# A change to a kernel

A Trainium2 kernel in Tile. Each change is traced through the code before it is run; then its result is given, and at the end why.

## The inputs

The reference program's inputs, by name, type and shape:

~~~text
L0_attn_x: float32 [4, 512, 128]
L0_attn_Wq: float32 [128, 128]
L0_attn_Wk: float32 [128, 128]
L0_attn_Wv: float32 [128, 128]
L0_attn_Wp: float32 [128, 128]
L0_attn_bp: float32 [128]
L0_attn_conv_w: float32 [128, 3]
L0_attn_conv_b: float32 [128]
L0_ffn_Wqkv: float32 [6, 128, 3072]
L0_ffn_q_scale: float32 [6, 64]
L0_ffn_k_scale: float32 [6, 64]
L0_ffn_Wo: float32 [6, 1024, 128]
L0_ffn_ln_g: float32 [6, 128]
L0_ffn_ln_b: float32 [6, 128]
L0_ffn_W1: float32 [6, 128, 682]
L0_ffn_b1: float32 [6, 682]
L0_ffn_W2: float32 [6, 341, 128]
L0_ffn_b2: float32 [6, 128]
L1_attn_Wq: float32 [128, 128]
L1_attn_Wk: float32 [128, 128]
L1_attn_Wv: float32 [128, 128]
L1_attn_Wo: float32 [128, 128]
L1_attn_alibi_slopes: float32 [16]
L1_attn_power: float32 [1]
L1_ffn_w_gate: int32 [384, 128]
L1_ffn_w_up: int32 [384, 128]
L1_ffn_w_down: int32 [128, 384]
~~~

## The kernel

This version passes the check below. Parts that the changes do not touch are left out, as marked.

~~~python
from contextlib import ExitStack
import concourse.bass as bass
import concourse.tile as tile
from concourse import mybir
from concourse.masks import make_identity
from concourse._compat import with_exitstack
F32 = mybir.dt.float32
I32 = mybir.dt.int32
BF16 = mybir.dt.bfloat16
AF = mybir.ActivationFunctionType
ALU = mybir.AluOpType
AX = mybir.AxisListType
PSUM = bass.MemoryType.PSUM
P = 128
NB, S, D = 4, 512, 128
DEPTH = 6
H0, DH0 = 16, 64
INNER = H0 * DH0
DIN = int(D * 4 * 2 / 3)
HCH = ((0, 128), (128, 128), (256, DIN - 256))
WIN = 32
KW = 2 * WIN
H1, DH1 = 16, 8
VA = DH1 + 1
HID = 384
@with_exitstack
def sandwich(ctx: ExitStack, tc: tile.TileContext, a: dict, out: bass.AP):
    nc = tc.nc
    const = ctx.enter_context(tc.tile_pool(name="const", bufs=1))
    stream = ctx.enter_context(tc.tile_pool(name="stream", bufs=1))
    ident = const.tile([P, P], F32, name="ident")
    make_identity(nc, ident)
    mean_w = const.tile([P, P], F32, name="mean_w")
    nc.vector.memset(mean_w, 1.0 / D)
    eps = const.tile([P, 1], F32, name="eps")
    nc.vector.memset(eps, 1e-5)
    def load(pool, name, src, dtype=F32, **kw):
        t = pool.tile(list(src.shape), dtype, name=name, **kw)
        nc.sync.dma_start(out=t, in_=src)
        return t
    cent = load(const, "cent", a["cent"])
    x = [stream.tile([P, S], F32, name=f"x{b}") for b in range(NB)]
    for b in range(NB):
        nc.sync.dma_start(out=x[b], in_=a["x"][:, b * S : (b + 1) * S])
    SETS = {
# ... lines 46 to 48 left out
    NOSYNC = mybir.DependencyInfo(mybir.DependencyClass.NoSync, mybir.DependencyReason.DATA)
    phase = {"set": None, "load": None, "used": [], "kept": False}
    def table_act(out, in_, func, **kw):
        if SETS[func] != phase["set"]:
            load_set = nc.scalar.preload_act_table_set(SETS[func])
            for name in () if phase["kept"] else phase["used"]:
                tc.add_manual_dep(load_set.ins, name, NOSYNC, reason="table phase")
            phase.update(set=SETS[func], load=load_set.ins.name, used=[])
        done = nc.scalar.activation(out, in_, func, **kw)
        if not phase["kept"]:
            tc.add_manual_dep(done.ins, phase["load"], NOSYNC, reason="table phase")
        phase["used"].append(done.ins.name)
    def layernorm(work, mm, src, tag="ln_xc"):
        pm = mm.tile([P, S], F32, tag="mm", name="ln_pm")
        nc.tensor.matmul(pm, lhsT=mean_w, rhs=src, start=True, stop=True)
        xc = work.tile([P, S], F32, tag=tag, name="ln_xc")
        nc.vector.tensor_tensor(xc, src, pm, ALU.subtract)
        sd = work.tile([P, S], F32, tag="ln_sd", name="ln_sd")
        nc.scalar.activation(sd, xc, AF.Square)
        pv = mm.tile([P, S], F32, tag="mm", name="ln_pv")
        nc.tensor.matmul(pv, lhsT=mean_w, rhs=sd, start=True, stop=True)
        table_act(sd, pv, AF.Ln, bias=eps)
        table_act(sd, sd, AF.Exp, scale=-0.5)
        return xc, sd
    def add_normed(work, mm, xb, y, tag="ln_xc"):
        xc, r = layernorm(work, mm, y, tag)
        nc.vector.tensor_tensor(xc, xc, r, ALU.mult)
        nc.gpsimd.tensor_tensor(xb, xb, xc, ALU.add)
    stack = ctx.enter_context(ExitStack())
    cp = stack.enter_context(tc.tile_pool(name="f0c", bufs=1))
    wp = stack.enter_context(tc.tile_pool(name="f0w", bufs=2))
    ws = {}
    def loaded(i, n, src, **kw):
        ws[i][n] = load(wp, f"{n}_{i}", src, tag=n, **kw)
    def load_qkv(i, hf, n):
        if n == 0:
            ws.setdefault(i, {})["qkv", hf] = wp.tile(
                [P, 3 * S], F32, tag=f"wqkv{hf}", name=f"wqkv{hf}_{i}"
            )
        at = slice(n * S, (n + 1) * S)
        nc.sync.dma_start(out=ws[i]["qkv", hf][:, at], in_=a["f0_wqkv"][i, hf][:, at])
    def rotary(i, n):
        tab = ws[i][f"tab{n}"]
        nc.gpsimd.tensor_tensor(
            tab, tab, ws[i]["qks"][:, n].unsqueeze(1).unsqueeze(1).to_broadcast([P, 4, 2, DH0]),
            ALU.mult,
        )
    halves = (
        (slice(0, 64), slice(WIN, WIN + S)), (slice(64, P), slice(WIN + 1, WIN + S + 1))
    )
    cur = slice(WIN, WIN + S)
    z = [cp.tile([P, WIN + S + 1], F32, name=f"z{b}") for b in range(NB)]
    with tc.tile_pool(name="a0w", bufs=1) as awp, tc.tile_pool(name="a0", bufs=4) as work, \
            tc.tile_pool(name="a0mm", bufs=8, space=PSUM) as mm:
        wq = load(awp, "wq", a["a0_wq"])
        wkv = load(awp, "wkv", a["a0_wkv"])
        par = load(awp, "par", a["a0_par"])
# ... lines 106 to 119 left out
        mask = cp.tile([P, 2, 4 * KW], BF16, name="mask")
        nc.gpsimd.tensor_copy(mask, mask_f)
        identb = cp.tile([P, P], BF16, name="identb")
        nc.gpsimd.tensor_copy(identb, ident)
        mean_c = cp.tile([P, 1], F32, name="mean_c")
        nc.gpsimd.memset(mean_c, 1.0 / D)
        mhalf = cp.tile([P, 4], F32, name="mhalf")
# ... lines 127 to 129 left out
        def bank():
            return mm.tile([P, S], F32, tag="mm", name="pm")
        def tile_of(n, tag=None):
            return work.tile([P, S], F32, tag=tag or n, name=n)
        def spread(pc):
            sd = tile_of("sd")
            nc.scalar.activation(sd, pc, AF.Square)
            yield
            pv = bank()
            nc.tensor.matmul(pv, lhsT=mean_w, rhs=sd, start=True, stop=True)
            table_act(sd, pv, AF.Ln, bias=eps)
            table_act(sd, sd, AF.Exp, scale=-0.5)
            yield
            return sd
        def linear(b):
# ... lines 145 to 163 left out
            qT, kt = tile_of("qT"), work.tile([P, 4, D], F32, name="kt")
            eq, ek = tile_of("eq"), work.tile([P, 4, D], F32, name="ek")
            nc.vector.tensor_scalar_min(eq, pq, 0.0)
            table_act(eq, eq, AF.Exp)
            vt = work.tile([P, 4, D + 1], F32, name="vt")
# ... lines 169 to 175 left out
            for h, pk in enumerate(pkv):
# ... lines 177 to 179 left out
                )
            nc.vector.scalar_tensor_tensor(qT, pq, 0.0, eq, ALU.max, ALU.add)
            loc = tile_of("loc")
            nc.scalar.activation(loc, xn, AF.Identity, bias=cb, scale=cw[:, 1:2])
            yield
            pst = bank()
# ... lines 186 to 190 left out
            kv = work.tile([P, D], F32, name="kv")
            nc.vector.tensor_tensor(kv, headmask, pst[:, 0:D], ALU.mult)
            ks = work.tile([P, D], F32, name="ks")
            nc.vector.tensor_scalar(ks, headmask, pst[:, D : D + 1], None, ALU.mult)
            yield
            pden = bank()
            nc.tensor.matmul(pden, lhsT=ks, rhs=qT, start=True, stop=True)
            pnum = bank()
            nc.tensor.matmul(pnum, lhsT=kv, rhs=qT, start=True, stop=True)
            den = tile_of("den", "eq")
            nc.vector.tensor_scalar_max(den, pden, 1e-6)
            table_act(den, den, AF.Ln)
            table_act(den, den, AF.Exp, scale=-1.0)
            nc.vector.scalar_tensor_tensor(
                loc[:, 1:S], xn[:, 0 : S - 1], cw[:, 0:1], loc[:, 1:S], ALU.mult, ALU.add
            )
            nc.vector.scalar_tensor_tensor(
                loc[:, 0 : S - 1], xn[:, 1:S], cw[:, 2:3], loc[:, 0 : S - 1], ALU.mult, ALU.add
            )
            yield
            nc.vector.tensor_tensor(den, den, pnum, ALU.mult)
            nc.gpsimd.tensor_tensor(loc, loc, den, ALU.add)
            yield
            po = bank()
            nc.tensor.matmul(po, lhsT=wo, rhs=loc, start=True, stop=True)
            y = tile_of("y", "qT")
            nc.scalar.activation(y, po, AF.Identity, bias=bp)
            yield
            pc = bank()
            nc.tensor.matmul(pc, lhsT=cent, rhs=y, start=True, stop=True)
            r = yield from spread(pc)
            nc.vector.tensor_tensor(y, pc, r, ALU.mult)
            nc.vector.tensor_tensor(x[b], x[b], y, ALU.add)
            yield
            pc = bank()
            nc.tensor.matmul(pc, lhsT=cent, rhs=x[b], start=True, stop=True)
            r = yield from spread(pc)
            for rows, cols in halves:
                nc.vector.tensor_tensor(z[b][rows, cols], pc[rows, :], r[rows, :], ALU.mult)
        phase["kept"] = True
        with tc.manual_schedule():
            going = [linear(b) for b in range(NB)]
            while going:
                going = [g for g in going if next(g, going) is not going]
        phase["kept"] = False
    with tc.tile_pool(name="f0", bufs=2) as work, \
            tc.tile_pool(name="f0mm", bufs=3, space=PSUM) as mm, \
            tc.tile_pool(name="f0sc", bufs=1, space=PSUM) as scp, \
            tc.tile_pool(name="f0py", bufs=1, space=PSUM) as pyp, \
            tc.tile_pool(name="f0av", bufs=1, space=PSUM) as avp:
        def bias_late(i):
            w = ws[i]
            pb = mm.tile([P, S], F32, tag="mm", name="pb")
            for k in range(6):
                h0, m = HCH[k % 3]
                nc.tensor.matmul(
                    pb[:m, k : k + 1],
                    lhsT=w["w1"][:, (k // 3) * DIN + h0 : (k // 3) * DIN + h0 + m],
                    rhs=w["par"][:, 5:6], start=True, stop=True,
                )
            w["bias"] = bias = wp.tile([P, 6], F32, tag="bias", bufs=1, name=f"bias_{i}")
            for c, m in ((0, P), (1, P), (2, HCH[2][1])):
                nc.vector.tensor_tensor(
                    bias[:m, c::3], pb[:m, c:6:3], w["par"][:m, 7 + c : 13 : 3], ALU.add
                )
        steps = [(i, b, hf) for i in range(DEPTH) for b in range(NB) for hf in range(2)]
        LAST = 4 * len(steps)
        proj = {}
        def project(k, j):
            i, b, hf = steps[k]
            n, t = divmod(j, 4)
            if j == 0:
                proj[k] = {
                    "ss": work.tile([P, 2, 4, 8], F32, name="ss"), "r": {}, "sq": {}, "t12": {}
                }
            pp = mm.tile([P, S], F32, tag="mm", name="pp")
            nc.tensor.matmul(
                pp, lhsT=z[b][:, WIN + t * P : WIN + (t + 1) * P],
                rhs=ws[i]["qkv", hf][:, n * S : (n + 1) * S], start=True, stop=True,
            )
            proj[k]["pp"] = pp
        def rotate(k, j):
            i = steps[k][0]
            o, (n, t) = proj[k], divmod(j, 4)
            t12 = o["t12"][j] = work.tile([P, 2, 8, DH0], F32, name="t12")
            nc.vector.tensor_tensor(
                t12,
                o["pp"].rearrange("p (h d) -> p h d", d=DH0).unsqueeze(1)
                .to_broadcast([P, 2, 8, DH0]),
                ws[i][f"tab{n}"][:, t].unsqueeze(2).to_broadcast([P, 2, 8, DH0]),
                ALU.mult,
            )
            sq = o["sq"][j] = work.tile([P, S], F32, tag="ln_sd", name="sq")
            nc.scalar.activation(sq, o["pp"], AF.Square)
        def rotated(k, j):
            o, (n, t) = proj[k], divmod(j, 4)
            r = o["r"][j] = work.tile(
                [P, 8, 2, 32], F32, tag=("rq", "rk")[n], bufs=(5, 6)[n], name="r"
            )
            t12 = o["t12"].pop(j)
            t1 = t12[:, 0].rearrange("p h (s d) -> p h s d", d=32)
            t2 = t12[:, 1].rearrange("p h (s d) -> p h s d", d=32)
            nc.gpsimd.tensor_tensor(r, t1, t2[:, :, ::-1, :], ALU.add)
        def squared(k, j):
            o, (n, t) = proj[k], divmod(j, 4)
            nc.vector.tensor_reduce(
                o["ss"][:, n, t, :], o["sq"].pop(j).rearrange("p (h d) -> p h d", d=DH0), AX.X,
                ALU.add,
            )
        def norms(k):
            o = proj[k]
            rn = o["rn"] = work.tile([P, 2, 4, 8], F32, bufs=3, name="rn")
            nc.vector.tensor_scalar_max(o["ss"], o["ss"], 1e-24)
            table_act(rn, o["ss"], AF.Ln)
            table_act(rn, rn, AF.Exp, scale=-0.5)
        def refined(k):
            o, flat = proj[k], "p n t h -> p (n t h)"
            y, ss = o["rn"].rearrange(flat), o["ss"].rearrange(flat)
            tn = work.tile([P, 2 * 4 * 8], F32, name="tn")
            nc.vector.scalar_tensor_tensor(tn, y, -0.5, y, ALU.mult, ALU.mult)
            nc.vector.tensor_tensor(tn, tn, ss, ALU.mult)
            nc.vector.scalar_tensor_tensor(y, tn, 1.5, y, ALU.add, ALU.mult)
        def normed(k, t):
            o = proj[k]
            v = o["r"][4 + t].rearrange("p h s d -> p h (s d)")
            nc.gpsimd.tensor_tensor(
                v, v, o["rn"][:, 1, t].unsqueeze(2).to_broadcast([P, 8, DH0]), ALU.mult
            )
        def turn_k(k, t):
            o = proj[k]
            if t == 0:
                o["kT"] = work.tile([P, 4, WIN + S], F32, name="kT")
                nc.gpsimd.memset(o["kT"][:, :, 0:WIN], 0.0)
            flat = o["r"].pop(4 + t).rearrange("p h s d -> p (h s d)")
            tp = mm.tile([P, 4, P], F32, tag="mm", name="tp")
            for p in range(4):
                nc.tensor.transpose(tp[:, p, :], flat[:, p * P : (p + 1) * P], ident)
            nc.scalar.copy(o["kT"][:, :, WIN + t * P : WIN + (t + 1) * P], tp)
        def flip_q(k, t):
            o = proj[k]
            if t == 0:
                o["qb"] = work.tile([P, 4, 4, 4, 32], F32, name="qb")
            nc.vector.transpose(
                o["qb"][:, :, :, t, :].rearrange("p f a q -> p a f q"),
                o["r"].pop(t).rearrange("p h s d -> p (h s) d").rearrange(
                    "p (a f) d -> p a f d", f=4
                ),
            )
        def place_q(k, n):
            o = proj[k]
            if n == 0:
                o["qT"] = work.tile([P, 4, 4, 4, 32], F32, name="qT")
            for f in range(4):
                nc.sync.dma_start(
                    out=o["qT"][32 * f : 32 * f + 32, n], in_=o["qb"][32 * n : 32 * n + 32, f]
                )
        def value(k, t):
            i, b, hf = steps[k]
            o = proj[k]
            if t == 0:
                o["vn"] = work.tile([P, 4, S], F32, name="vn")
            pv = mm.tile([P, S], F32, tag="mm", name="pv")
            nc.tensor.matmul(
                pv, lhsT=z[b][:, WIN + t * P : WIN + (t + 1) * P],
                rhs=ws[i]["qkv", hf][:, 2 * S :], start=True, stop=True,
            )
            nc.scalar.copy(o["vn"][:, t, :], pv)
            if t == 3:
                vn = o["vn"]
                ve = work.tile([P, 4, S], F32, name="ve")
                nc.sync.dma_start(out=ve[32:P], in_=vn[0:96])
                nc.sync.dma_start(out=ve[0:32, 1:4], in_=vn[96:P, 0:3])
                nc.sync.dma_start(out=ve[0:32, 0], in_=vn[96:P, 3])
                o["vs"] = (ve, vn)
        def score(k, p):
            o = proj[k]
            sc = scp.tile([P, 2, S], F32, tag="sc", name="sc")
            scores = o["sc"] = sc[:, :, 0 : 4 * KW].rearrange("p e (j k) -> p e j k", k=KW)
            for w in range(4):
                for e in range(2):
                    rows = slice(64 * e, 64 * e + 64)
                    nc.tensor.matmul(
                        sc[32 * w : 32 * w + 32, e, 0 : 4 * KW],
                        lhsT=identb[rows, 64 * e : 64 * e + 32], rhs=mask[rows, int(w == 0)],
                        start=True, stop=False, skip_group_check=True,
                    )
            for j in range(4):
                for w in range(4):
                    q0 = j * P + w * WIN
                    for e in range(2):
                        rows = slice(64 * e, 64 * e + 64)
                        nc.tensor.matmul(
                            scores[32 * w : 32 * w + 32, e, j, :],
                            lhsT=o["qT"][rows, w, p, j, :],
                            rhs=o["kT"][rows, p, q0 : q0 + KW],
                            start=False, stop=True, skip_group_check=True,
                        )
            top = o["top"] = work.tile([P, 2, 4], F32, name="top")
            nc.vector.tensor_reduce(top, scores, AX.X, ALU.max, negate=True)
            o["rq"] = o["rn"][:, 0, :, 2 * p : 2 * p + 2]
            nc.vector.tensor_tensor(top, top, o["rq"].rearrange("p j e -> p e j"), ALU.mult)
            o["pr"] = work.tile([P, 2, 4, KW], F32, name="pr")
            o["den"] = work.tile([P, 2, 4], F32, name="den")
        def exponentials(k, e):
            o = proj[k]
            for j in range(4):
                table_act(
                    o["pr"][:, e, j, :], o["sc"][:, e, j, :], AF.Exp,
                    bias=o["top"][:, e, j : j + 1], scale=o["rq"][:, j, e : e + 1],
                    accum_out=o["den"][:, e, j : j + 1],
                )
        def normalise(k):
            o = proj[k]
            nc.vector.reciprocal(o["den"], o["den"])
            nc.gpsimd.tensor_tensor(
                o["pr"], o["pr"], o["den"].unsqueeze(3).to_broadcast([P, 2, 4, KW]), ALU.mult
            )
            return o["pr"]
        def by_key(pr):
            blocks = work.tile([P, 2, 8, 32], F32, name="blocks")
            nc.vector.transpose(
                blocks.rearrange("p b n q -> p n b q"),
                pr.rearrange("p e j (b q) -> p (e j) b q", q=32),
            )
            pT = work.tile([P, 2, 8, 32], F32, name="pT")
            for h in (0, 64):
                even, odd = slice(h, h + 32), slice(h + 32, h + 64)
                nc.sync.dma_start(out=pT[odd, 0], in_=blocks[even, 1])
                nc.sync.dma_start(out=pT[even, 1], in_=blocks[odd, 0])
            return pT, blocks
        def in_place(pT, blocks):
            for h in (0, 64):
                even, odd = slice(h, h + 32), slice(h + 32, h + 64)
                nc.gpsimd.tensor_copy(pT[even, 0], blocks[even, 0])
                nc.gpsimd.tensor_copy(pT[odd, 1], blocks[odd, 1])
        def weighted(k, p, pT):
            vs = proj[k]["vs"]
            av = avp.tile([P, 2, S], F32, name="av")
            for j in range(4):
                for c in range(2):
                    for h in range(2):
                        rows = slice(64 * h, 64 * h + 64)
                        for e in range(2):
                            nc.tensor.matmul(
                                av[64 * e : 64 * e + 64, h, 64 * j + 32 * c : 64 * j + 32 * c + 32],
                                lhsT=vs[c][rows, j, (2 * p + e) * DH0 : (2 * p + e + 1) * DH0],
                                rhs=pT[rows, c, 4 * e + j, :], start=True, stop=True,
                            )
            return av[:, :, 0:256].rearrange("p h (j c) -> p j h c", j=4)
        def output(i, c, t, py):
            nc.tensor.matmul(py, lhsT=ws[i]["wo"][:, c, :], rhs=t, start=(c == 0), stop=(c == 7))
        ff = {}
        def ff_part(i, b, part):
            w, zb = ws[i], z[b]
            if part == 1:
                for rows, cols in halves:
                    nc.vector.tensor_tensor(
                        zb[rows, cols], zb[rows, cols], ff["py"][rows, :], ALU.add
                    )
            elif part == 2:
                pc = mm.tile([P, S], F32, tag="mm", name="pc")
                nc.tensor.matmul(pc, lhsT=cent, rhs=zb[:, cur], start=True, stop=True)
                ff["sq"] = work.tile([P, S], F32, tag="ffsq", bufs=1, name="ffsq")
                nc.scalar.activation(ff["sq"], pc, AF.Square)
                ff["xg"] = work.tile([P, S], F32, tag="xg", bufs=1, name="xg")
                nc.scalar.activation(ff["xg"], pc, AF.Copy, scale=w["par"][:, 4:5])
            elif part == 3:
                pv = mm.tile([P, S], F32, tag="mm", name="pvar")
                for t in range(4):
                    nc.tensor.matmul(
                        pv[:, t : t + 1], lhsT=ff["sq"][:, t * P : (t + 1) * P], rhs=mean_c,
                        start=True, stop=True,
                    )
                rs = ff["rs"] = work.tile([P, 4], F32, name="rs")
                nc.vector.tensor_scalar_add(rs, pv[:, 0:4], 1e-5)
                nc.gpsimd.tensor_tensor(rs, rs, mhalf, ALU.pow)
            elif part == 4:
                pr = mm.tile([P, S], F32, tag="mm", name="prs")
                for t in range(4):
                    nc.tensor.matmul(
                        pr[:, t * P : (t + 1) * P],
                        lhsT=ff["rs"][:, t : t + 1].to_broadcast([P, P]),
                        rhs=ident, start=True, stop=True,
                    )
                nc.vector.tensor_tensor(ff["xg"], ff["xg"], pr, ALU.mult)
            elif part == 5:
                ff["gl"] = []
                for c, (h0, m) in enumerate(HCH):
                    pg = mm.tile([P, S], F32, tag="mm", name="pg")
                    nc.tensor.matmul(
                        pg[:m], lhsT=w["w1"][:, DIN + h0 : DIN + h0 + m], rhs=ff["xg"],
                        start=True, stop=True,
                    )
                    gl = work.tile([P, S], F32, tag="gl", bufs=3, name="gl")
                    table_act(gl[:m], pg[:m], AF.Gelu, bias=w["bias"][:m, 3 + c : 4 + c])
                    ff["gl"].append(gl)
            else:
                for c in ((0, 1), (2,))[part - 6]:
                    h0, m = HCH[c]
                    pa = mm.tile([P, S], F32, tag="mm", name="pa")
                    nc.tensor.matmul(
                        pa[:m], lhsT=w["w1"][:, h0 : h0 + m], rhs=ff["xg"], start=True, stop=True
                    )
                    gl = ff["gl"][c]
                    nc.vector.scalar_tensor_tensor(
                        gl[:m], pa[:m], w["bias"][:m, c : c + 1], gl[:m], ALU.add, ALU.mult
                    )
                if part == 7:
                    py = mm.tile([P, S], F32, tag="mm", name="py")
                    for c, (_, m) in enumerate(HCH):
                        nc.tensor.matmul(
                            py, lhsT=w["w2"][:m, c, :], rhs=ff["gl"][c][:m, :],
                            start=(c == 0), stop=(c == 2),
                        )
                    for rows, cols in halves:
                        nc.vector.scalar_tensor_tensor(
                            zb[rows, cols], py[rows, :], w["par"][rows, 6:7], zb[rows, cols],
                            ALU.add, ALU.add,
                        )
        res = {}
        def residual(b, part):
            if not res:
                t = wp.tile([P, 3 * S], F32, tag="wqkv0", name="res")
                res.update(y=t[:, 0:S], sd=t[:, S : 2 * S])
            y, sd = res["y"], res["sd"]
            if part == 1:
                for rows, cols in halves:
                    nc.gpsimd.tensor_copy(y[rows, :], z[b][rows, cols])
            elif part == 2:
                pc = mm.tile([P, S], F32, tag="mm", name="pc")
                nc.tensor.matmul(pc, lhsT=cent, rhs=y, start=True, stop=True)
                nc.scalar.activation(sd, pc, AF.Square)
                nc.vector.tensor_copy(y, pc)
            elif part == 3:
                pv = mm.tile([P, S], F32, tag="mm", name="pv")
                nc.tensor.matmul(pv, lhsT=mean_w, rhs=sd, start=True, stop=True)
                table_act(sd, pv, AF.Ln, bias=eps)
                table_act(sd, sd, AF.Exp, scale=-0.5)
            elif part == 4:
                nc.vector.tensor_tensor(y, y, sd, ALU.mult)
                nc.gpsimd.tensor_tensor(x[b], x[b], y, ALU.add)
        def inside(s, ahead):
            k, q = divmod(s + ahead, 4)
            return (k, q) if 0 <= k < len(steps) else None
        bias_late(0)
        def weights(i, at):
            if i > 0 and at == 9:
                loaded(i, "par", a["f0_par"][i], bufs=1)
                loaded(i, "w1", a["f0_w1"][i], bufs=1)
            elif i > 0 and at == 10:
                loaded(i, "w2", a["f0_w2"][i], bufs=1)
            elif i > 0 and at == 12:
                bias_late(i)
            if i + 1 == DEPTH:
                return
            i += 1
            if at in (5, 6, 7):
                load_qkv(i, 0, at - 5)
            elif at in (11, 13, 14):
                load_qkv(i, 1, (11, 13, 14).index(at))
            elif at == 15:
                loaded(i, "wo", a["f0_wo"][i])
            elif at == 17:
                loaded(i, "qks", a["f0_qks"][i], bufs=1)
                loaded(i, "tab0", a["rot"][:, 0])
            elif at == 18:
                loaded(i, "tab1", a["rot"][:, 1])
            elif at in (19, 20):
                rotary(i, at - 19)
        phase["kept"] = True
        with tc.manual_schedule():
            for s in range(-9, LAST + 14):
                here, late, rot, flip = inside(s, 0), inside(s, -1), inside(s, 9), inside(s, 8)
                fold, turn, val = inside(s, 5), inside(s, 4), inside(s, 3)
                if rot:
                    project(rot[0], 2 * rot[1])
                if late:
                    exponentials(late[0], 1)
                if rot:
                    rotate(rot[0], 2 * rot[1])
                if turn:
                    turn_k(*turn)
                    place_q(*turn)
                back = inside(s, -3)
                if back:
                    i, b, hf = steps[back[0]]
                    c = 4 * hf + back[1]
                    if c == 0:
                        ff["py"] = pyp.tile([P, S], F32, name="py")
                    output(i, c, attn, ff["py"])
                if fold and fold[1] == 0:
                    norms(fold[0])
                if rot:
                    rotated(rot[0], 2 * rot[1])
                if flip:
                    flip_q(*flip)
                if late:
                    pr = normalise(late[0])
                if rot:
                    project(rot[0], 2 * rot[1] + 1)
                    rotate(rot[0], 2 * rot[1] + 1)
                    rotated(rot[0], 2 * rot[1] + 1)
                if here:
                    score(*here)
                back = inside(s, -2)
                if back:
                    av = weighted(*back, by_keys)
                    attn = work.tile([P, S], F32, tag="attn", name="attn")
                    nc.scalar.copy(attn.rearrange("p (j h c) -> p j h c", j=4, h=2), av)
                if late:
                    by_keys, blocks = by_key(pr)
                if fold and fold[1] == 0:
                    refined(fold[0])
                if rot:
                    squared(rot[0], 2 * rot[1])
                    squared(rot[0], 2 * rot[1] + 1)
                if fold:
                    normed(*fold)
                if late:
                    in_place(by_keys, blocks)
                if here:
                    exponentials(here[0], 0)
                if val:
                    value(*val)
                done, part = divmod(s - 1, 8)
                if 1 <= part and 1 <= done <= DEPTH * NB:
                    ff_part(*divmod(done - 1, NB), part)
                if 1 <= part and DEPTH * NB - NB + 2 <= done <= DEPTH * NB + 1:
                    residual(done - 2 - NB * (DEPTH - 1), part)
                if here:
                    weights(*divmod(s, 32))
        phase["kept"] = False
    stack.close()
    with tc.tile_pool(name="a1w", bufs=1) as wp, tc.tile_pool(name="a1", bufs=2) as work, \
            tc.tile_pool(name="a1s", bufs=3, space=PSUM) as sp, \
            tc.tile_pool(name="a1o", bufs=2, space=PSUM) as op:
# ... lines 627 to 629 left out
        far = load(wp, "far", a["far"])
        par = load(wp, "par", a["a1_par"])
        selden = load(wp, "selden", a["selden"])
        tri = load(wp, "tri", a["tri"])
        power = par[:, 8:9]
        scale = 1.0 / DH1**0.5 * 16.0
        two = wp.tile([P, 1], F32, name="two")
        nc.vector.memset(two, 2.0)
        one = wp.tile([P, 1], F32, name="one")
        nc.vector.memset(one, 1.0)
        tiny = wp.tile([P, 1], F32, name="tiny")
        nc.vector.memset(tiny, 1e-6)
        mp = wp.tile([P, 1], F32, name="mp")
        nc.vector.memset(mp, 10000.0)
        table_act(mp, mp, AF.Ln, bias=two, scale=2.0)
        nc.vector.tensor_scalar(mp, mp, -1.0, None, ALU.mult)
        table_act(mp, mp, AF.Exp, scale=power)
        masked = wp.tile([P, S], F32, name="masked")
        nc.vector.tensor_scalar(masked, tri, mp, None, ALU.mult)
        ext = []
        for n in range(2):
            e = wp.tile([P, 4, S], F32, name=f"ext{n}")
            for g in range(4):
                nc.vector.tensor_scalar(
                    e[:, g], far[:, n], par[:, 4 * n + g : 4 * n + g + 1], None, ALU.mult
                )
            ext.append(e)
        def normed(src, dst):
            pm = sp.tile([P, 2, S], F32, tag="sc", name="ln")
            nc.tensor.matmul(pm[:, 0], lhsT=mean_w, rhs=src, start=True, stop=True)
            nc.vector.tensor_tensor(dst, src, pm[:, 0], ALU.subtract)
            sd = work.tile([P, S], F32, tag="ln_sd", name="ln_sd")
            nc.scalar.activation(sd, dst, AF.Square)
            nc.tensor.matmul(pm[:, 1], lhsT=mean_w, rhs=sd, start=True, stop=True)
            table_act(sd, pm[:, 1], AF.Ln, bias=eps)
            table_act(sd, sd, AF.Exp, scale=-0.5)
            nc.gpsimd.tensor_tensor(dst, dst, sd, ALU.mult)
        RUNS = (((0, 0, 0),), ((3, 3, 0), (1, 1, P)), ((2, 2, 0),))
        WIDTH = (S, S, 2 * P)
        def projected(b):
            xn = work.tile([P, S], F32, name="xn")
            normed(x[b], xn)
            qk = []
            for n in range(2):
                t = work.tile([P, 4, S], F32, tag=f"qk{n}", name="qk")
                for g2 in range(2):
                    pq = sp.tile([P, 2, S], F32, tag="sc", name="pq")
                    for e in range(2):
                        nc.tensor.matmul(
                            pq[:, e], lhsT=wqk[:, n, 2 * g2 + e, :], rhs=xn, start=True, stop=True
                        )
                    at = slice(2 * g2, 2 * g2 + 2)
                    if n == 0:
                        nc.vector.scalar_tensor_tensor(
                            t[:, at], pq, scale, ext[n][:, at], ALU.mult, ALU.add
                        )
                    else:
                        nc.vector.tensor_tensor(t[:, at], pq, ext[n][:, at], ALU.add)
                qk.append(t)
            va = work.tile([P, 4, H1, 32], F32, name="va")
            nc.gpsimd.memset(va, 0.0)
            nc.gpsimd.memset(va[:, :, :, DH1 : DH1 + 1], 1.0)
            pv = sp.tile([P, 2, S], F32, tag="sc", name="pv")
            for k in range(4):
                nc.tensor.matmul(
                    pv[:, 0, k * P : (k + 1) * P], lhsT=xn[:, k * P : (k + 1) * P], rhs=wv,
                    start=True, stop=True,
                )
            for k in range(4):
                nc.scalar.copy(
                    va[:, k, :, 0:DH1],
                    pv[:, 0, k * P : (k + 1) * P].rearrange("p (h d) -> p h d", d=DH1),
                )
            return qk, va
        def scores(qk, g, i):
            la = work.tile([P, 4, S], F32, tag="la", bufs=3, name="la")
            lb = work.tile([P, 4, S], F32, tag="lb", bufs=5, name="lb")
            pss = [sp.tile([P, 2, S], F32, tag="sc", name="ps") for _ in range(2)]
            for k, q0, at in RUNS[i]:
                n = (4 - k) * P
                for h in range(4):
                    nc.tensor.matmul(
                        pss[h // 2][:, h % 2, at : at + n],
                        lhsT=qk[1][32 * h : 32 * h + 32, g, k * P : (k + 1) * P],
                        rhs=qk[0][32 * h : 32 * h + 32, g, q0 * P : q0 * P + n],
# ... lines 715 to 717 left out
            for u in range(2):
                src, up = pss[u][:, :, 0:n], lb[:, 2 * u : 2 * u + 2, 0:n]
                nc.vector.tensor_scalar(up, src, 0.0, None, ALU.max)
                nc.vector.scalar_tensor_tensor(
                    la[:, 2 * u : 2 * u + 2, 0:n], up, 2.0, src, ALU.mult, ALU.subtract
                )
            return la[:, :, 0:n], lb[:, :, 0:n]
        def logs(la, lb):
            table_act(la, la, AF.Ln, bias=two, scale=2.0)
            table_act(lb, lb, AF.Ln, bias=one, scale=2.0)
            nc.gpsimd.tensor_tensor(lb, lb, la, ALU.subtract)
        def powers(lb, i):
            table_act(lb, lb, AF.Exp, scale=power)
            for _, _, at in RUNS[i]:
                d = lb[:, :, at : at + P]
                nc.gpsimd.affine_select(
                    out=d, in_=d, pattern=[[0, 4], [1, P]], compare_op=ALU.is_ge,
                    fill=0.0, base=0, channel_multiplier=-1,
                )
        def masked_sums(va, g):
            po = op.tile([P, S], F32, tag="po", name="po")
            for k in (3, 2, 1, 0):
                nc.tensor.matmul(
                    po[:, 0 : (k + 1) * P],
                    lhsT=va[:, k, 4 * g : 4 * g + 4, :].rearrange("p h d -> p (h d)"),
                    rhs=masked[:, (3 - k) * P :],
                    start=(k == 3), stop=False, skip_group_check=True,
                )
            return po
        def values(va, g, i, po, lb):
            for k, _, at in RUNS[i]:
                n = (4 - k) * P
                for h in range(4):
                    nc.tensor.matmul(
                        po[32 * h : 32 * h + 32, k * P : S],
                        lhsT=va[:, k, 4 * g + h, :], rhs=lb[:, h, at : at + n],
                        start=False, stop=(k == 2), skip_group_check=True,
                    )
        def normalised(po):
            os = work.tile([P, S], F32, name="os")
            nc.scalar.copy(os, po)
            pd = sp.tile([P, 2, S], F32, tag="sc", name="pd")
            nc.tensor.matmul(pd[:, 0], lhsT=selden, rhs=os, start=True, stop=True)
            rd = work.tile([P, S], F32, name="rd")
            table_act(rd, pd[:, 0], AF.Ln, bias=tiny)
            table_act(rd, rd, AF.Exp, scale=-1.0)
            on = work.tile([P, S], F32, tag="on", bufs=5, name="on")
            nc.gpsimd.tensor_tensor(on, os, rd, ALU.mult)
            return on
        def finish(b, ons):
            py = op.tile([P, S], F32, tag="po", name="py")
            for g in range(4):
                nc.tensor.matmul(
                    py, lhsT=wo[:, g, :], rhs=ons[g], start=(g == 0), stop=(g == 3)
                )
            y = work.tile([P, S], F32, name="y")
            nc.scalar.copy(y, py)
            yn = work.tile([P, S], F32, name="yn")
            normed(y, yn)
            nc.gpsimd.tensor_tensor(x[b], x[b], yn, ALU.add)
        parts = [(b, g, i) for b in range(NB) for g in range(4) for i in range(3)]
        proj = {0: projected(0)}
# ... lines 780 to 801 left out
    with tc.tile_pool(name="f1w", bufs=1) as wp, tc.tile_pool(name="f1", bufs=2) as work, \
            tc.tile_pool(name="f1mm", bufs=6, space=PSUM) as mm:
        ws = []
        for n in ("wg", "wu", "wd"):
            raw = load(wp, f"{n}_int", a[f"f1_{n}"], I32)
            t = wp.tile([P, HID], F32, name=n)
# ... lines 808 to 811 left out
        for b in range(NB):
            xc, r = layernorm(work, mm, x[b])
            xn = work.tile([P, S], F32, bufs=4, name="xn")
# ... lines 815 to 817 left out
        for xn in xns:
            hs = []
            for c in range(3):
                pg = mm.tile([P, S], F32, tag="mm", name="pg")
                nc.tensor.matmul(pg, lhsT=wg[:, c * P : (c + 1) * P], rhs=xn, start=True, stop=True)
                pu = mm.tile([P, S], F32, tag="mm", name="pu")
                nc.tensor.matmul(pu, lhsT=wu[:, c * P : (c + 1) * P], rhs=xn, start=True, stop=True)
                hh = work.tile([P, S], F32, tag="hh", bufs=6, name="hh")
# ... lines 826 to 828 left out
            py = mm.tile([P, S], F32, tag="mm", name="py")
# ... lines 830 to 833 left out
            y = work.tile([P, S], F32, bufs=4, name="y")
# ... lines 835 to 839 left out
def constants():
# ... lines 841 to 847 left out
    scale = base[None, :] ** ((t - f(S // 2)) / f(WIN // 2))[:, None]
    inv = f(1.0) / scale
    cos, sin = np.cos(freqs), np.sin(freqs)
    rot = np.stack(
        [
            np.stack([np.concatenate([cos, cos], 1) * np.tile(m, 2),
                      np.concatenate([sin, -sin], 1) * np.tile(m, 2)], 1)
# ... lines 855 to 858 left out
    rot = rot.reshape(4, P, 2, 2, DH0).transpose(1, 2, 0, 3, 4)
# ... lines 860 to 897 left out
    par = np.zeros((DEPTH, P, 13), f)
    par[:, :, 4], par[:, :, 5], par[:, :, 6] = i["L0_ffn_ln_g"], i["L0_ffn_ln_b"], i["L0_ffn_b2"]
    w2 = np.zeros((DEPTH, P, 3, D), f)
# ... lines 901 to 914 left out
    par = np.ones((4, 32, 9), f)
# ... lines 916 to 924 left out
def kernel(**inputs):
# ... lines 926 to 932 left out
    for name, v in host.items():
        v = np.ascontiguousarray(v)
        arrays[f"in_{name}"] = v
        args[name] = nc.dram_tensor(
            f"in_{name}", v.shape, mybir.dt.from_np(v.dtype), kind="ExternalInput"
        ).ap()
    out = nc.dram_tensor("out_0", (D, NB * S), F32, kind="ExternalOutput").ap()
# ... lines 940 to 945 left out
~~~

## The check

Each version is built for the chip and then run in the instruction-level simulator with its race detector on. The run must end, and the outputs must be finite and agree with the reference within bounds. A version can fail by a data race, a semaphore race, a deadlock, NaN or inf, wrong values, a read of memory that it has not written, or a refusal by the build. The simulator fills memory that was never written with NaN and refuses most reads of bytes that still belong to an earlier tile. Tile gives a tile its slot at its first write; tiles of one tag take their slots in the order in which the code first writes them, while other ready work may be reordered; a deadlock over slots is found when the kernel is built. The race detector takes semaphore waits and drains, with what follows from them, as order. Queue order serves between TensorE's matmuls and transposes, except in the row-tile case below; on another engine it does not order a compute instruction's write after an earlier compute instruction's read, whatever the distance. It also counts as data races, when nothing orders them, two engines on one PSUM bank and 32-partition quadrant, reads included; two matmuls from different row tiles of one tiling mode into one bank and quadrant; and two Pool instructions in which different Q7 cores both read or both write the same 16 partitions, the cores being counted from each operand's start partition. A wait on an engine's compute instruction covers its earlier compute instructions. Most reads of SBUF or PSUM bytes last written under another tensor's name are refused, padding included.

## Change 1, to the kernel above

~~~diff
--- before.py
+++ after.py
@@ -325,7 +325,7 @@
             tp = mm.tile([P, 4, P], F32, tag="mm", name="tp")
             for p in range(4):
                 nc.tensor.transpose(tp[:, p, :], flat[:, p * P : (p + 1) * P], ident)
-            nc.scalar.copy(o["kT"][:, :, WIN + t * P : WIN + (t + 1) * P], tp)
+            return o["kT"][:, :, WIN + t * P : WIN + (t + 1) * P], tp
         def flip_q(k, t):
             o = proj[k]
             if t == 0:
@@ -344,7 +344,7 @@
                 nc.sync.dma_start(
                     out=o["qT"][32 * f : 32 * f + 32, n], in_=o["qb"][32 * n : 32 * n + 32, f]
                 )
-        def value(k, t):
+        def value(k, t, copy):
             i, b, hf = steps[k]
             o = proj[k]
             if t == 0:
@@ -354,7 +354,7 @@
                 pv, lhsT=z[b][:, WIN + t * P : WIN + (t + 1) * P],
                 rhs=ws[i]["qkv", hf][:, 2 * S :], start=True, stop=True,
             )
-            nc.scalar.copy(o["vn"][:, t, :], pv)
+            copy(o["vn"][:, t, :], pv)
             if t == 3:
                 vn = o["vn"]
                 ve = work.tile([P, 4, S], F32, name="ve")
@@ -365,7 +365,7 @@
         def score(k, p):
             o = proj[k]
             sc = scp.tile([P, 2, S], F32, tag="sc", name="sc")
-            scores = o["sc"] = sc[:, :, 0 : 4 * KW].rearrange("p e (j k) -> p e j k", k=KW)
+            scores = sc[:, :, 0 : 4 * KW].rearrange("p e (j k) -> p e j k", k=KW)
             for w in range(4):
                 for e in range(2):
                     rows = slice(64 * e, 64 * e + 64)
@@ -385,27 +385,25 @@
                             rhs=o["kT"][rows, p, q0 : q0 + KW],
                             start=False, stop=True, skip_group_check=True,
                         )
-            top = o["top"] = work.tile([P, 2, 4], F32, name="top")
-            nc.vector.tensor_reduce(top, scores, AX.X, ALU.max, negate=True)
-            o["rq"] = o["rn"][:, 0, :, 2 * p : 2 * p + 2]
-            nc.vector.tensor_tensor(top, top, o["rq"].rearrange("p j e -> p e j"), ALU.mult)
-            o["pr"] = work.tile([P, 2, 4, KW], F32, name="pr")
-            o["den"] = work.tile([P, 2, 4], F32, name="den")
-        def exponentials(k, e):
-            o = proj[k]
+            raw = sc[:, 0, 4 * KW : 4 * KW + 8].rearrange("p (e j) -> p e j", e=2)
+            nc.vector.tensor_reduce(raw, scores, AX.X, ALU.max, negate=True)
+            top = work.tile([P, 2, 4], F32, name="top")
+            rq = o["rn"][:, 0, :, 2 * p : 2 * p + 2]
+            nc.vector.tensor_tensor(top, raw, rq.rearrange("p j e -> p e j"), ALU.mult)
+            pr = work.tile([P, 2, 4, KW], F32, name="pr")
+            return scores, top, rq, pr, work.tile([P, 2, 4], F32, name="den")
+        def exponentials(pair, e):
+            scores, top, rq, pr, den = pair
             for j in range(4):
                 table_act(
-                    o["pr"][:, e, j, :], o["sc"][:, e, j, :], AF.Exp,
-                    bias=o["top"][:, e, j : j + 1], scale=o["rq"][:, j, e : e + 1],
-                    accum_out=o["den"][:, e, j : j + 1],
-                )
-        def normalise(k):
-            o = proj[k]
-            nc.vector.reciprocal(o["den"], o["den"])
+                    pr[:, e, j, :], scores[:, e, j, :], AF.Exp,
+                    bias=top[:, e, j : j + 1], scale=rq[:, j, e : e + 1],
+                    accum_out=den[:, e, j : j + 1],
+                )
+        def normalise(pr, den):
             nc.gpsimd.tensor_tensor(
-                o["pr"], o["pr"], o["den"].unsqueeze(3).to_broadcast([P, 2, 4, KW]), ALU.mult
-            )
-            return o["pr"]
+                pr, pr, den.unsqueeze(3).to_broadcast([P, 2, 4, KW]), ALU.mult
+            )
         def by_key(pr):
             blocks = work.tile([P, 2, 8, 32], F32, name="blocks")
             nc.vector.transpose(
@@ -484,7 +482,7 @@
                     gl = work.tile([P, S], F32, tag="gl", bufs=3, name="gl")
                     table_act(gl[:m], pg[:m], AF.Gelu, bias=w["bias"][:m, 3 + c : 4 + c])
                     ff["gl"].append(gl)
-            else:
+            elif part < 8:
                 for c in ((0, 1), (2,))[part - 6]:
                     h0, m = HCH[c]
                     pa = mm.tile([P, S], F32, tag="mm", name="pa")
@@ -495,18 +493,18 @@
                     nc.vector.scalar_tensor_tensor(
                         gl[:m], pa[:m], w["bias"][:m, c : c + 1], gl[:m], ALU.add, ALU.mult
                     )
-                if part == 7:
-                    py = mm.tile([P, S], F32, tag="mm", name="py")
-                    for c, (_, m) in enumerate(HCH):
-                        nc.tensor.matmul(
-                            py, lhsT=w["w2"][:m, c, :], rhs=ff["gl"][c][:m, :],
-                            start=(c == 0), stop=(c == 2),
-                        )
-                    for rows, cols in halves:
-                        nc.vector.scalar_tensor_tensor(
-                            zb[rows, cols], py[rows, :], w["par"][rows, 6:7], zb[rows, cols],
-                            ALU.add, ALU.add,
-                        )
+            else:
+                py = mm.tile([P, S], F32, tag="mm", name="py")
+                for c, (_, m) in enumerate(HCH):
+                    nc.tensor.matmul(
+                        py, lhsT=w["w2"][:m, c, :], rhs=ff["gl"][c][:m, :],
+                        start=(c == 0), stop=(c == 2),
+                    )
+                for rows, cols in halves:
+                    nc.vector.scalar_tensor_tensor(
+                        zb[rows, cols], py[rows, :], w["par"][rows, 6:7], zb[rows, cols],
+                        ALU.add, ALU.add,
+                    )
         res = {}
         def residual(b, part):
             if not res:
@@ -534,10 +532,9 @@
             return (k, q) if 0 <= k < len(steps) else None
         bias_late(0)
         def weights(i, at):
-            if i > 0 and at == 9:
+            if i > 0 and at == 10:
                 loaded(i, "par", a["f0_par"][i], bufs=1)
                 loaded(i, "w1", a["f0_w1"][i], bufs=1)
-            elif i > 0 and at == 10:
                 loaded(i, "w2", a["f0_w2"][i], bufs=1)
             elif i > 0 and at == 12:
                 bias_late(i)
@@ -559,17 +556,28 @@
                 rotary(i, at - 19)
         phase["kept"] = True
         with tc.manual_schedule():
-            for s in range(-9, LAST + 14):
-                here, late, rot, flip = inside(s, 0), inside(s, -1), inside(s, 9), inside(s, 8)
-                fold, turn, val = inside(s, 5), inside(s, 4), inside(s, 3)
+            for s in range(-10, LAST + 14):
+                here, late = inside(s, 0), inside(s, -1)
+                rot, rotl, flip = inside(s, 10), inside(s, 9), inside(s, 9)
+                fold, turn, val = inside(s, 6), inside(s, 5), inside(s, 3)
+                done, part = divmod(s - 1, 8)
+                copy = nc.scalar.copy
+                if part == 5 and 1 <= done <= DEPTH * NB:
+                    copy = nc.vector.tensor_copy
+                if fold and fold[1] > 0:
+                    normed(*fold)
+                if late:
+                    _, _, _, pr, den = pair
+                if here:
+                    pair = score(*here)
                 if rot:
                     project(rot[0], 2 * rot[1])
-                if late:
-                    exponentials(late[0], 1)
+                if here:
+                    exponentials(pair, 0)
                 if rot:
                     rotate(rot[0], 2 * rot[1])
                 if turn:
-                    turn_k(*turn)
+                    place, tp = turn_k(*turn)
                     place_q(*turn)
                 back = inside(s, -3)
                 if back:
@@ -578,41 +586,46 @@
                     if c == 0:
                         ff["py"] = pyp.tile([P, S], F32, name="py")
                     output(i, c, attn, ff["py"])
+                if late:
+                    nc.vector.reciprocal(den, den)
+                if rotl:
+                    squared(rotl[0], 2 * rotl[1] + 1)
                 if fold and fold[1] == 0:
                     norms(fold[0])
                 if rot:
                     rotated(rot[0], 2 * rot[1])
-                if flip:
-                    flip_q(*flip)
                 if late:
-                    pr = normalise(late[0])
+                    normalise(pr, den)
                 if rot:
                     project(rot[0], 2 * rot[1] + 1)
+                if here:
+                    exponentials(pair, 1)
+                if turn:
+                    nc.scalar.copy(place, tp)
+                if rot:
                     rotate(rot[0], 2 * rot[1] + 1)
-                    rotated(rot[0], 2 * rot[1] + 1)
-                if here:
-                    score(*here)
+                if fold and fold[1] == 0:
+                    refined(fold[0])
                 back = inside(s, -2)
                 if back:
                     av = weighted(*back, by_keys)
                     attn = work.tile([P, S], F32, tag="attn", name="attn")
-                    nc.scalar.copy(attn.rearrange("p (j h c) -> p j h c", j=4, h=2), av)
+                    copy(attn.rearrange("p (j h c) -> p j h c", j=4, h=2), av)
                 if late:
                     by_keys, blocks = by_key(pr)
+                if rot:
+                    rotated(rot[0], 2 * rot[1] + 1)
+                    squared(rot[0], 2 * rot[1])
                 if fold and fold[1] == 0:
-                    refined(fold[0])
-                if rot:
-                    squared(rot[0], 2 * rot[1])
-                    squared(rot[0], 2 * rot[1] + 1)
-                if fold:
                     normed(*fold)
                 if late:
                     in_place(by_keys, blocks)
-                if here:
-                    exponentials(here[0], 0)
+                if flip:
+                    flip_q(*flip)
                 if val:
-                    value(*val)
-                done, part = divmod(s - 1, 8)
+                    value(*val, copy)
+                if part == 0 and 2 <= done <= DEPTH * NB + 1:
+                    ff_part(*divmod(done - 2, NB), 8)
                 if 1 <= part and 1 <= done <= DEPTH * NB:
                     ff_part(*divmod(done - 1, NB), part)
                 if 1 <= part and DEPTH * NB - NB + 2 <= done <= DEPTH * NB + 1:
~~~

### Trace

1. The hunks, in order.
 - `turn_k` returns the `kT` slice and `tp`; the copy moves to the loop (tags "mm", `kT`).
 - `value` takes its copy function (`vn`, "mm" bank).
 - `score` no longer stores into `o`; it reduces into `raw`, columns 256 to 263 of `sc[:, 0]`, then writes SBUF `top`, and returns `scores, top, rq, pr, den`.
 - `exponentials` and `normalise` take those tiles; the reciprocal leaves `normalise`.
 - `ff_part`: part 7 keeps the third `pa`; the `w2` product and the update of `zb` become part 8.
 - `weights`: par and w1 load at 10 instead of 9, with w2.
 - The loop starts at -10; offsets are rot 10, rotl 9, flip 9, fold 6, turn 5, val 3. The calls are reordered, and `copy` is VectorE's when part is 5.

2. Can `score` find `kT` and `qT` complete? Turn of (k, t) runs at s = 4k-5+t, so 4k-5 to 4k-2. The copy `nc.scalar.copy(place, tp)` is in the same trip. `score(k, 0)` runs at 4k. Complete by two trips.

3. Does a third `kT` or `qT` ask for a slot too early? The pool has bufs=2. Step k+2 starts at s = 4(k+2)-5 = 4k+3, which is also the trip of `score(k, 3)`. `pair = score(*here)` now stands above `turn_k`, so the memset of `kT` and the first DMA of `place_q` wait on matmuls already issued. No cycle.

4. `place_q` reads all four t of `qb`. Flips run at 4k-9+t, the last at 4k-6; placing starts at 4k-5. A third `qb` begins at 4k-1, after the last placing at 4k-2.

5. Query tiles "rq", 5 slots. Rotated: r0, r1 at 4k-10, r2, r3 at 4k-9. Flips pop them at -9, -8, -7, -6. At 4k-6 the next r0 takes the fifth slot and the next r1 takes r0's, free since -9; r3 is popped later in that trip without blocking either. At 4k-5 the next r2 and r3 take those of r1 and r2, popped at -8 and -7.

6. Key tiles "rk", 6 slots. Written at -8, -8, -7, -7; turned at -5, -4, -3, -2. The next four come at -4, -4 (slots five and six) and -3, -3 (slots of the tiles turned at -5 and -4). Normed: t=0 at -6 after `refined`, t=1..3 at the head of -5, -4, -3; each turn is one trip after its norm. Ordered as the data needs.

7. Is `ss` whole at `norms`? `norms(k)` runs at 4k-6. Even j is reduced at 4k-10+q, odd j at 4k-9+q. The last, j=7, falls at 4k-6, and `squared(rotl[0], 2 * rotl[1] + 1)` stands just above `norms`. Whole.

8. Tag "ln_sd", 2 slots, now carries an odd `sq` across trips. Trip: `rotate` even writes the slot whose even tile was reduced late in the previous trip; the carried odd tile is reduced; then `rotate` odd takes its slot; then even is reduced. At most two live, and each release precedes the need. `t12`: even is consumed before odd is written, one live at a time.

9. `rn`, bufs=3: first write 4k-6, last read in `exponentials` at 4k+3. The fourth is written at 4(k+3)-6 = 4k+6. Fits.

10. `sc`, bufs=1: both calls of `exponentials(pair, ...)` are in the trip of `score`, so the next first matmul waits on earlier instructions. `pr` and `den`, bufs=2: late's pair is unpacked before the name is rebound; late's `reciprocal`, `normalise` and `by_key` end in trip s+1, and the third pair is first written in s+2. The final late trip, s=192, uses the pair from 191.

11. Is `raw` legal and safe? The output is fp32 in PSUM, written by VectorE, which the Trainium skill (PSUM) allows for 4-byte dtypes. `raw` has shape [P, 2, 4], matching the reduction. The next op reads one PSUM tensor and one SBUF tensor, within the one-PSUM-input limit. Scores occupy columns 0 to 255, so 256 to 263 overlap nothing; no matmul accumulates there, so written-bits do not matter. Every byte of `raw` is written under `sc` before it is read.

12. Can ScalarE read bank 0 of `sc` while VectorE still reads `raw`? `bias=top[:, e, j : j + 1]` comes from that very VectorE op, so the first Exp follows its completion. No later VectorE access to `sc` exists until the next tile, whose first matmul waits for the release.

13. "mm" banks, 3 slots: even `pp`, `tp`, odd `pp`. The even `pp` is read by `rotate` before `turn_k`, so when odd `pp` is asked for, `tp` is the only unread one. `tp` and odd `pp` are then both read before `value` and the ff parts. At most two are pending together. `bias_late`, at the end of a trip, sees none pending.

14. Part 8. For block B, part p runs at 8B+9+p; part 7 at 8B+16, part 8 at 8B+17 through `divmod(done - 2, NB)`. `gl` is next written at 8B+22, so the three tiles last. Next-layer projection of the same b, k = 2B+8, begins at 4k-10 = 8B+22, after `zb` is updated. The last value of the old layer is at 8B+4. Last block B=23: part 8 at s=201, inside the loop's end of 205. `residual` part 1 is at 8B+18, one trip later; its part 4 for B=23 is s=205, the last trip.

15. Single-slot weights. Last reader of layer i-1: B=4i-1, part 8 at 32i+9. par, w1 and w2 load at 32i+10. First reader of new par is part 2 of B=4i at 32i+11; bias at 12, with the old bias last read at 32i+8. This is why 9 became 10: both sides close.

16. Rotary tables: project and rotate of layer i+1 first run at 32(i+1)-10 = 32i+22; `rotary` runs at 32i+19 and 20, qkv loads by 14. Slots with bufs=2 have been out of use since layer i-1: its last value is at 32i-4, its last output at 32i+2, and `wo` reloads at 32i+15. In time.

17. `copy` on VectorE: PSUM to SBUF in fp32, legal. It covers `attn` and `vn[:, t]`. `vn` and `ve` timing is unchanged: values at 4k-3 to 4k, weighted from 4k+2 to 4k+5, third `vn` first written at 4k+5 after `weighted`. `attn` is read by `output` in the next trip, with two slots.

18. `by_keys`: `weighted` stands above `by_key`, so it takes the result for s-2. Pool instructions keep their start partitions; only their places move. No SBUF tile grows or is added. `SETS` is left out; the activation functions used are the same and `table_act` still loads a set when it differs.

19. Weighing: no slot cycle, unwritten read, bank conflict or stale value was found. The riskiest new access is VectorE's `raw` in the bank that ScalarE then reads, closed by `bias=top[...]`; next is the late `zb` update, closed by 8B+17 against 8B+22. The forecast is that the version passes.

Verdict before the run: it passes the check (chance of passing: 90 in 100).

### Result

The version passed the check. It also gave the right result on a Trainium2 chip.

## Why change 1 passed

A near version read memory that it had not written, or went out of bounds:

~~~text
RuntimeError: Attempt to read data for sbuf tensor den_925 (id: 181) accessed memory that's partially uninitialized
~~~

From that version to this one (the hunks that bear on the fault; one other is left out):

~~~diff
--- before.py
+++ after.py
@@ -386,28 +386,23 @@
                             start=False, stop=True, skip_group_check=True,
                         )
-            top = o["top"] = work.tile([P, 2, 4], F32, name="top")
             raw = sc[:, 0, 4 * KW : 4 * KW + 8].rearrange("p (e j) -> p e j", e=2)
             nc.vector.tensor_reduce(raw, scores, AX.X, ALU.max, negate=True)
-            o["rq"] = o["rn"][:, 0, :, 2 * p : 2 * p + 2]
-            nc.vector.tensor_tensor(top, raw, o["rq"].rearrange("p j e -> p e j"), ALU.mult)
-            o["pr"] = work.tile([P, 2, 4, KW], F32, name="pr")
-            o["den"] = work.tile([P, 2, 4], F32, name="den")
-        def exponentials(k, e):
-            o = proj[k]
+            top = work.tile([P, 2, 4], F32, name="top")
+            rq = o["rn"][:, 0, :, 2 * p : 2 * p + 2]
+            nc.vector.tensor_tensor(top, raw, rq.rearrange("p j e -> p e j"), ALU.mult)
+            pr = work.tile([P, 2, 4, KW], F32, name="pr")
+            return scores, top, rq, pr, work.tile([P, 2, 4], F32, name="den")
+        def exponentials(pair, e):
+            scores, top, rq, pr, den = pair
             for j in range(4):
                 table_act(
-                    o["pr"][:, e, j, :], o["sc"][:, e, j, :], AF.Exp,
-                    bias=o["top"][:, e, j : j + 1], scale=o["rq"][:, j, e : e + 1],
-                    accum_out=o["den"][:, e, j : j + 1],
-                )
-        def inverse(k):
-            o = proj[k]
-            nc.vector.reciprocal(o["den"], o["den"])
-        def normalise(k):
-            o = proj[k]
+                    pr[:, e, j, :], scores[:, e, j, :], AF.Exp,
+                    bias=top[:, e, j : j + 1], scale=rq[:, j, e : e + 1],
+                    accum_out=den[:, e, j : j + 1],
+                )
+        def normalise(pr, den):
             nc.gpsimd.tensor_tensor(
-                o["pr"], o["pr"], o["den"].unsqueeze(3).to_broadcast([P, 2, 4, KW]), ALU.mult
-            )
-            return o["pr"]
+                pr, pr, den.unsqueeze(3).to_broadcast([P, 2, 4, KW]), ALU.mult
+            )
         def by_key(pr):
             blocks = work.tile([P, 2, 8, 32], F32, name="blocks")
@@ -572,10 +567,12 @@
                 if fold and fold[1] > 0:
                     normed(*fold)
+                if late:
+                    _, _, _, pr, den = pair
                 if here:
-                    score(*here)
+                    pair = score(*here)
                 if rot:
                     project(rot[0], 2 * rot[1])
                 if here:
-                    exponentials(here[0], 0)
+                    exponentials(pair, 0)
                 if rot:
                     rotate(rot[0], 2 * rot[1])
@@ -591,5 +588,5 @@
                     output(i, c, attn, ff["py"])
                 if late:
-                    inverse(late[0])
+                    nc.vector.reciprocal(den, den)
                 if rotl:
                     squared(rotl[0], 2 * rotl[1] + 1)
@@ -599,9 +596,9 @@
                     rotated(rot[0], 2 * rot[1])
                 if late:
-                    pr = normalise(late[0])
+                    normalise(pr, den)
                 if rot:
                     project(rot[0], 2 * rot[1] + 1)
                 if here:
-                    exponentials(here[0], 1)
+                    exponentials(pair, 1)
                 if turn:
                     nc.scalar.copy(place, tp)
~~~

The easiest place to break was the hand-over of one trip's `pr` and `den` to the next. `score(*here)` now stands above the reciprocal and `normalise` of the previous score. For q = 1, 2, 3, `here` and `late` name the same k, so both would share one `proj[k]`. The line `_, _, _, pr, den = pair`, placed before `pair = score(*here)`, keeps the old tiles. Both halves of that `den` were written in the previous trip. With bufs=2, the old and new tiles fit together.

The near version kept `o["den"]`. There `score` put a new tile in it, `exponentials(here[0], 0)` filled only e = 0, and `inverse(late[0])` then ran `nc.vector.reciprocal(o["den"], o["den"])` over the whole new tile. Half e = 1 was unwritten until `exponentials(here[0], 1)`, later in the trip. The message says this: `den_925` "partially uninitialized". `normalise(late[0])` would likewise have taken the new `pr` (not run, since the read stops first).

In the kernel before the change, `exponentials(late[0], 1)` and `normalise(late[0])` came before `score(*here)`, so one dictionary entry was enough. The deciding rule, that unwritten bytes may as a rule not be read, comes from the check and the message; the wrong binding comes from the code.

The trace in hindsight. The deciding step is 10: "late's pair is unpacked before the name is rebound", with both halves filled in the trip of `score`. It names the binding that the near version lacked. Step 19 ranks `raw` as the riskiest access instead; `raw` stands in both versions and the near run did not complain of it.

Recounted, the trip numbers hold. Step 15 overreaches in "This is why 9 became 10": the call of `weights` comes after part 8 in the same trip, so a load at 32i+9 would also stand behind the last reader. The code does not give the reason for the move.

The pass settles for this build the slot orders of steps 3 to 9 and 13. Step 18 assumed that the left-out `SETS` is unchanged; the diff shows no edit there.

To carry over. When a software-pipelined loop moves the producer of step s above the consumers of step s-1, check that each consumer holds its own tile reference, and not a dictionary entry that the producer has just replaced.
